# A change to a kernel

A Trainium2 kernel in raw Bass. Each change is traced through the code before it is run; then its result is given, and at the end why.

## The inputs

From the reference program:

~~~python
kernel_name = 'mk_recurrent_d1_jaxref_r8_9545c3'
~~~

The reference program's inputs, by name, type and shape:

~~~text
L0_attn_qkv: float32 [2, 1024, 256]
L0_attn_in_proj: float32 [768, 256]
L0_attn_in_proj_bias: float32 [768]
L0_attn_out_w: float32 [256, 256]
L0_attn_out_b: float32 [256]
L0_attn_alibi_slopes: float32 [16]
L0_ffn_w_norm: float32 [256]
L0_ffn_w_router: float32 [256, 32]
L0_ffn_w_gate: float32 [32, 256, 176]
L0_ffn_w_up: float32 [32, 256, 176]
L0_ffn_w_down: float32 [32, 176, 256]
L0_ffn_sw_gate: float32 [256, 704]
L0_ffn_sw_up: float32 [256, 704]
L0_ffn_sw_down: float32 [704, 256]
L0_ffn_w_shared_gate: float32 [256, 1]
~~~

## The kernel

This version passes the check below. Parts that the changes do not touch are left out, as marked.

~~~python
from contextlib import ExitStack
import concourse.bass as bass
from concourse import mybir
F32 = mybir.dt.float32
F32R = mybir.dt.float32r
BF16 = mybir.dt.bfloat16
I32 = mybir.dt.int32
U32 = mybir.dt.uint32
ALU = mybir.AluOpType
ACT = mybir.ActivationFunctionType
AX_X = mybir.AxisListType.X
P = 128
B, S, D = 2, 1024, 256
T = B * S
NT = T // P
NQ = S // P
KC = D // P
H = 16
DH = D // H
E, TOPK, F, CAP = 32, 4, 176, 128
FE = F // 2
FS = 704
NF = -(-FS // P)
FSZ = [min(P, FS - P * c) for c in range(NF)]
SCALE = float(DH) ** -0.5
# ... lines 26 to 30 left out
UNITS = B * H
SLOTS = 4
# ... lines 33 to 35 left out
BLK = 256
BROWS = 65
O_BANK, AUX = 5, 6
TR, SA, GU, SB, DN = range(5)
# ... lines 40 to 56 left out
DIRECT = UNITS - NQ
def value_order(batch):
# ... lines 59 to 61 left out
    while any(queues.values()):
        c = min((c for c in queues if queues[c]), key=lambda c: (filled[c], -c))
        s, _ = queues[c].pop(0)
# ... lines 65 to 67 left out
def build(nc, x, in_proj, in_b, out_w, out_b, slopes, w_norm, w_router, w_gate, w_up, w_down,
          sw_gate, sw_up, sw_down, w_sg, out):
    ctx = ExitStack()
    with ctx:
        def sb(name, shape, dt=F32):
            return ctx.enter_context(nc.sbuf_tensor(name, shape, dt))
        def sem(name):
            return ctx.enter_context(nc.semaphore(name))
# ... lines 76 to 78 left out
        moe_rows = dram("moe_rows", (T + CAP, D))
        q_parts = dram("q_parts", (3, B * D, S), BF16)
        k_parts = dram("k_parts", (3, B * D, S), BF16)
        q_alibi = dram("q_alibi", (UNITS, 15, S), BF16)
        k_alibi = dram("k_alibi", (UNITS, 15, S), BF16)
        att_rows = dram("att_rows", (B * D, S))
        XN = sb("XN", [P, NT, D])
# ... lines 86 to 88 left out
        XNT = sb("XNT", [P, KC, T])
        XFT = sb("XFT", [P, KC, T])
        SH = XNT[:, :, :].rearrange("p a (t d) -> p (a t) d", d=D)
        ATTS = XN[:, :, :].rearrange("p t d -> p (t d)").rearrange("p (a b s) -> p a b s", b=B, a=KC)
        PROJ = [stf[:, 512 * n:512 * (n + 1)] for n in (0, 1, 4, 5)]
        VS = sb("VS", [P, UNITS, NQ * DH])
        PB = sb("PB", [P, 2, 36 * P])
        pbf = PB[:, :, :].rearrange("p a n -> p (a n)")
        OH = pbf[:, 0:1024].bitcast(BF16).rearrange("p (t k e) -> p t k e", t=NT, k=TOPK)
        PROD = pbf[:, 3072:4096].bitcast(BF16).rearrange("p (t k e) -> p t k e", t=NT, k=TOPK)
# ... lines 99 to 110 stand in the diff
            .rearrange("p (h n c) -> p h n c", h=2, c=CAP)
        MOE = XFT[:, :, :].rearrange("p c n -> p (c n)")
        TANH = [WDS[:, :, :, :].rearrange("p r a d -> p (r a d)")[:, 512 * n:512 * (n + 1)] for n in range(4)]
        TANH += [VS[:, :, :].rearrange("p u n -> p (u n)")[:, 512 * n:512 * (n + 1)] for n in range(4, 8)]
        SWGH = sb("SWGH", [P, KC, FS], F32R)
        SWUH = sb("SWUH", [P, KC, FS], F32R)
        SWGL = sb("SWGL", [P, KC, FS], F32R)
        SWUL = sb("SWUL", [P, KC, FS], F32R)
# ... lines 119 to 125 left out
        IDF = sb("IDF", [P, P])
# ... lines 127 to 131 left out
        SL = sb("SL", [H, 1])
        SLR = sb("SLR", [H, 2])
        SLB = sb("SLB", [H, 3], BF16)
        SLP = sb("SLP", [H, 3])
        vsb = VS[0:H, :, :].rearrange("p u n -> p (u n)").bitcast(BF16).rearrange("p (a s) -> p a s", s=S)
# ... lines 137 to 140 left out
        ET = sb("ET", [P, 2, BLK])
# ... lines 142 to 154 left out
        IOC = sb("IOC", [P, CAP], BF16)
# ... lines 156 to 161 left out
        UL = sb("UL", [P, UNITS])
# ... lines 163 to 170 left out
        VH = sb("VH", [P, 2, NQ, 2 * DH])
        OEV = sb("OEV", [P, SLOTS, 2, P])
        SEL = OEV[:, :, :, :].rearrange("p r t q -> p (r t q)").rearrange("p (k c d) -> p k c d", k=8, c=4)
        XES = sb("XES", [P, 2 * (D + E) + KC * P])
        XE = XES[:, 0:2 * (D + E)].rearrange("p (r d) -> p r d", r=2)
        XET = XES[:, 2 * (D + E):].rearrange("p (c m) -> p c m", c=KC)
# ... lines 177 to 182 stand in the diff
        BREST = VH[0:1, :, :, :].rearrange("p a t d -> p (a t d)")
        BPART = HE[0:1, :, :].rearrange("p a n -> p (a n)").bitcast(BF16)
        ZROW = HS[0:H, 0:2, :].rearrange("p a n -> p (a n)").bitcast(BF16)
# ... lines 186 to 188 left out
        MB = RT[:, :].bitcast(BF16).rearrange("p (t e) -> p t e", e=E)
        QV = [pbf[:, o:o + 512] for o in (4096, 4608, 5120)] + [ET[:, :, :].rearrange("p a n -> p (a n)")]
# ... lines 191 to 193 left out
        XFH = sb("XFH", [P, KC, BLK], F32R)
        XFL = sb("XFL", [P, KC, BLK], F32R)
        SGB = sb("SGB", [P, 2])
        PSB = ctx.enter_context(nc.psum_tensor("PSB", [P, 8, 512], F32))
        psf = PSB[:, :, :].rearrange("p a n -> p (a n)")
# ... lines 199 to 202 left out
        sw_loaded = sem("sw_loaded")
# ... lines 204 to 247 left out
        v_ready = sem("v_ready")
        o_evacuated = sem("o_evacuated")
        o_stored = [sem(f"o_stored{r}") for r in range(SLOTS)]
# ... lines 251 to 257 left out
        aux_ready = [sem(f"aux_ready{b}") for b in range(2)]
        shared_out = sem("shared_out")
        tanh_ready = sem("tanh_ready")
        silu_chain = sem("silu_chain")
        silu_done = sem("silu_done")
        block_ready = sem("block_ready")
        scale_ready = sem("scale_ready")
# ... lines 265 to 270 stand in the diff
        att_loaded = [sem(f"att_loaded{b}") for b in range(B)]
        x_again = [sem(f"x_again{b}") for b in range(B)]
        shared_added = sem("shared_added")
        moe_loaded = [sem(f"moe_loaded{g}") for g in range(NT // 2)]
        fin_gate = sem("fin_gate")
        fin_product = sem("fin_product")
# ... lines 277 to 283 stand in the diff
        stored = sem("stored")
        def bank(n):
            return PSB[:, n % 8, :]
        class Link:
            def __init__(self, eng, semaphore):
                self.eng, self.semaphore, self.n = eng, semaphore, 0
# ... lines 290 to 293 left out
        def values_of(g):
            b, t = 2 * g // NQ, 2 * g % NQ
            return VS[:, b * H:(b + 1) * H, DH * t:DH * (t + 2)].rearrange("p h (a d) -> p a h d", a=2)
        def products_of(n):
            return bank(n).rearrange("p (a h d) -> p a h d", a=2, d=DH)
# ... lines 299 to 301 left out
        def unit(it, k, per=1, add=0):
            return it * (SLOTS * per) + (per * k + add)
        def turn(it, k, n, per=1, add=0):
            return it * (SLOTS // n * per) + (per * (k // n) + add)
        def aux(it, k, a):
            n = AUX_TASKS * k + a
            return n % 2, it * (SLOTS * AUX_TASKS // 2) + n // 2
        def silu_index(k, task):
            return 10 * (k // SLOTS) + 3 * (k % SLOTS) + (0 if k % SLOTS == 3 else {SA: 0, GU: 1, SB: 2}[task])
        def silu(it, k, task):
            return it * 10 + silu_index(k, task)
        def aux_done(it, k, task):
            if task == TR:
# ... lines 315 to 321 stand in the diff
            for k in range(-LEAD, first):
                phase(0, k)
# ... lines 324 to 326 left out
            for k in range(first + SLOTS * turns, UNITS + 1):
                phase(0, k)
        def exists(it, k):
            return not isinstance(it, int) or 0 <= k < UNITS
        def is_last(it, k):
            return isinstance(it, int) and unit(it, k) == UNITS - 1
        block = ctx.enter_context(nc.Block())
        @block.sync
        def _(sp):
            x_t = x.rearrange("b (t p) d -> p (b t) d", p=P)
            for g in range(4):
                sp.dma_start(XN[:, 4 * g:4 * g + 4, :], x_t[:, 4 * g:4 * g + 4, :]).then_inc(x_loaded[g], 16)
# ... lines 339 to 346 left out
            sp.dma_start(WN[:, :], w_norm.partition_broadcast(P)).then_inc(row_loaded, 16)
            sp.dma_start(BR[:, D:2 * D], out_b.rearrange("(a d) -> a d", a=1)).then_inc(row_loaded, 16)
# ... lines 349 to 359 stand in the diff
            sp.wait_ge(slope_rows_ready, 1)
            sp.wait_ge(int_rows_ready, 5)
            for b in range(B):
                qa = q_alibi[b * H:(b + 1) * H, 3:15].rearrange("h (p r) s -> h p r s", r=4)
                ka = k_alibi[b * H:(b + 1) * H, 3:15].rearrange("h (p r) s -> h p r s", r=4)
                for dst, r, src in ((qa, 0, None), (qa, 2, None), (ka, 1, None), (ka, 3, None),
                                    (ka, 0, 0), (ka, 2, 1), (qa, 1, 2), (qa, 3, 3)):
                    source = SROW if src is None else \
                        IROW[:, src:src + 1, :].broadcast_to([H, 3, S])
                    sp.dma_start(dst[:, :, r, :], source).then_inc(alibi_stored, 16)
                sp.dma_start(k_alibi[b * H:(b + 1) * H, 0:3], ONER.unsqueeze(1).broadcast_to([H, 3, S]))\
                    .then_inc(alibi_stored, 16)
                sp.dma_start(q_alibi[b * H:(b + 1) * H, 0:3], ZROW.unsqueeze(1).broadcast_to([H, 3, S]))\
# ... lines 373 to 375 left out
            sp.dma_start(moe_rows[T:T + CAP], XN[:, 0, :]).then_inc(moe_started, 16)
# ... lines 377 to 394 left out
            def load_operand(t, rows, plan, alibi, u_head, u, semaphore):
                one = rows[:, bass.ds(u_head, DH), :]
                for r, part in enumerate(plan):
                    sp.dma_start(t[r * DH:(r + 1) * DH, :], one[part]).then_inc(semaphore, 16)
                sp.dma_start(t[SHIFT:ROWS, :], alibi[bass.ds(u, 1)].rearrange("a r s -> (a r) s"))\
# ... lines 400 to 403 left out
                load_operand(KS[slot], k_parts, (0, 0, 0, 1, 1, 2), k_alibi, u_head, u, stack_loaded[slot])
            def load_stack(u_head, u, slot):
# ... lines 406 to 414 stand in the diff
            for r in range(RING):
                sp.wait_ge(split_stored[r], 16 * len(range(r, 8, RING)))
# ... lines 417 to 421 left out
            load_queries(DH, 1, 1)
            store_parts(11)
            load_keys(DH, 1, 1)
            for n in range(12, 16):
                store_parts(n)
            for u in (2, 3):
                load_stack(u * DH, u, u)
# ... lines 429 to 434 left out
            def phase(it, k):
                if k >= 1 and exists(it, k + 3):
                    hold(sp, p2_ready, unit(it, k, NQ))
                    load_stack(unit(it, k, DH, 3 * DH), unit(it, k, 1, 3), (k + 3) % SLOTS)
                w = k + LEAD
                if exists(it, w - 1) and exists(it, w + 3):
                    bank_, before = aux(it, w - 1, DN)
                    hold(sp, aux_ready[bank_], before + 1)
                    load_expert(unit(it, w, 1, 3), (w + 3) % SLOTS)
                if isinstance(it, int) and k == UNITS - 1:
# ... lines 445 to 449 left out
                if isinstance(it, int) and k == DIRECT + 1:
                    load_again(0)
                if isinstance(it, int) and k == DIRECT + 2:
                    load_again(1)
            def store_shift(it, k):
                hold(sp, c_turned, unit(it, k, 1, 1))
                rows = QS[k % SLOTS]
                for a in range(3):
                    sp.dma_start(rows[SHIFT + a:SHIFT + a + 1, :].rearrange("o (t q) -> o t q", q=P),
                                 CT[NQ * a:NQ * a + NQ, :]).then_inc(c_rows_ready, 16)
            def store_heads(it, k):
                hold(sp, o_evacuated, unit(it, k, 1, 1))
# ... lines 462 to 467 stand in the diff
                    sp.dma_start(rows[:, c:NQ - c:NQ - 1 - 2 * c, :], OEV[32 * c:32 * c + DH, k % SLOTS, :, :])\
                        .then_inc(o_stored[k % SLOTS], 16)
            def load_again(b):
                heads = H if b == 0 else DIRECT
                for r in range(SLOTS):
                    sp.wait_ge(o_stored[r], 64 * (heads // SLOTS + 1))
# ... lines 474 to 484 stand in the diff
                sp.wait_ge(shared_out, 2 * (UNITS // SLOTS) - 2)
                moe_t = moe_rows[0:T].rearrange("(t p) d -> p t d", p=P)
                for g in range(NT // 2):
                    sp.dma_start(MOE[:, 512 * g:512 * (g + 1)].rearrange("p (t d) -> p t d", d=D), moe_t[:, 2 * g:2 * g + 2, :])\
                        .then_inc(moe_loaded[g], 16)
            for r in range(SLOTS):
# ... lines 491 to 502 stand in the diff
                if n >= 8:
                    pe.wait_ge(pro_free[n % 8], n // 8)
# ... lines 505 to 507 left out
            for m in range(4):
                o = begin(W0 + m)
                for a in range(2):
                    for c in range(KC):
                        src = INW[:, 2 * m + a, c * P:(c + 1) * P] if m < 3 else OW[:, a, c * P:(c + 1) * P]
                        ins = pe.transpose(o[:, (2 * a + c) * P:(2 * a + c + 1) * P], src, IDF[:, :])
                ins.then_inc(pro_ready[(W0 + m) % 8], 1)
            def transpose_rows(base, src_t, ready):
                for g in range(8):
                    o = begin(base + g)
                    pe.wait_ge(ready, 2 * g + 2)
                    for a in range(2):
                        for c in range(KC):
                            ins = pe.transpose(o[:, (2 * a + c) * P:(2 * a + c + 1) * P],
                                               src_t[:, 2 * g + a, c * P:(c + 1) * P], IDF[:, :])
# ... lines 523 to 621 left out
            def pass2(it, k, s, ahead):
# ... lines 623 to 631 left out
                else:
                    pe.wait_ge(exp1_done, UNITS * NQ)
# ... lines 634 to 643 left out
            def values(it, k, batch):
                par = k % 2
                if batch == 0:
                    pe.wait_ge(o_evacuated, unit(it, k))
                    pe.wait_ge(v_ready, unit(it, k, 1, 1))
                    pe.wait_ge(c_turned, unit(it, k, 1, 2) if exists(it, k + 1) else UNITS)
# ... lines 650 to 662 left out
            def aux_begin(it, k, task):
                if task >= 2:
                    pe.wait_ge(*aux_done(it, k, task - 2))
                elif k >= 1:
                    pe.wait_ge(*aux_done(it, k - 1, task + AUX_TASKS - 2))
                b, _ = aux(it, k, task)
                return PSB[:, AUX + b, :], aux_ready[b]
            def c_transpose(it, k):
                pe.wait_ge(c_parts_ready, unit(it, k, 1, 1))
                if k >= 2:
                    pe.wait_ge(c_turned, unit(it, k))
                    pe.wait_ge(o_evacuated, unit(it, k, 1, -1))
                pe.transpose(PSB[0:3 * NQ, O_BANK, C_COL:C_COL + P // 2].bitcast(BF16),
                             C3[:, :, :].rearrange("p a t -> p (a t)"), IDB[:, :]).then_inc(c_flipped, 1)
            def expert_transpose(it, k, o, ready):
                pe.wait_ge(xe_loaded[k % 2], turn(it, k, 2, 16, 16))
                for c in range(KC):
                    ins = pe.transpose(o[:, c * P:(c + 1) * P], XE[:, k % 2, c * P:(c + 1) * P], IDF[:, :])
                ins.then_inc(ready, 1)
            def expert_up(it, k, part):
                slot = k % SLOTS
                b, _ = aux(it, k, GU)
                o, ready = PSB[:, AUX + b, :], aux_ready[b]
                if part == 0:
# ... lines 687 to 703 stand in the diff
            def shared(it, k, task, part):
                slot, which = k % SLOTS, 0 if task == SA else 1
                b, _ = aux(it, k, task)
                o, ready = PSB[:, AUX + b, :], aux_ready[b]
                if part == 0:
                    aux_begin(it, k, task)
                if slot < 3:
                    ch = 2 * slot + which
                    m = FSZ[ch]
                    if k == 0 and ch == 0 and part == 0:
                        pe.wait_ge(sw_loaded, 16 * 10)
                        pe.wait_ge(sw_split, 2 * SLOTS)
                    if ch == 0 and part == 0:
                        pe.wait_ge(block_ready, turn(it, k, SLOTS, 2, 2))
                    high, left = (SWUH, SWUL) if part else (SWGH, SWGL)
                    for c in range(KC):
                        for w, v in ((high, XFH), (high, XFL), (left, XFH)):
                            ins = pe.matmul(o[0:m, part * BLK:(part + 1) * BLK], w[:, c, ch * P:ch * P + m],
                                            v[:, c, :], start=(c == 0 and v is XFH and w is high),
                                            stop=(c == KC - 1 and w is left))
                else:
                    if which == 0 and part == 0:
                        pe.wait_ge(silu_done, silu(it, k, GU))
                    for ch in range(3 * part, 3 * part + 3):
# ... lines 728 to 730 left out
                if part:
                    ins.then_inc(ready, 1)
            def project_part(g, c):
                b, o = 2 * g // NQ, PSB[:, PROJECT_BANK[g], :]
                for a in range(2):
                    t = (2 * g + a) % NQ
                    ins = pe.matmul(o[:, a * D:(a + 1) * D], ATTS[:, c, b, t * P:(t + 1) * P], OWT[:, c, :],
                                    start=(c == 0 and a == 0), stop=(c == KC - 1), skip_group_check=True)
                return ins
            def project(g):
                if g == 0:
                    pe.wait_ge(exp1_done, UNITS * NQ)
                    pe.wait_ge(att_loaded[0], 16)
                if g == 1:
                    pe.wait_ge(ye_ready, UNITS)
                    pe.wait_ge(shared_out, 2 * (UNITS // SLOTS))
                if 3 <= g < 7:
                    pe.wait_ge(part_out, g - 2)
                if g == 4:
                    pe.wait_ge(att_loaded[1], 16)
                if g == 7:
                    pe.wait_ge(exp2_done, UNITS * NQ - 1)
                project_part(g, 0)
                add_bias(PSB[:, PROJECT_BANK[g], :], D)
                if g < NT // 4:
# ... lines 756 to 763 stand in the diff
                for s in range(NQ):
                    if exists(it, k + 2):
                        pass1(it, k + 2, s)
# ... lines 767 to 770 left out
                    if s == 1 and exists(it, w - 1):
                        expert_down(it, w - 1, *aux_begin(it, w - 1, DN))
# ... lines 773 to 777 left out
                        shared(it, w, SA, s - 2)
                    if s in (4, 5) and exists(it, w):
# ... lines 780 to 785 stand in the diff
                        project(s - (NQ - 4))
                    if is_last(it, k) and s in (3, 5, 7):
# ... lines 788 to 793 left out
        def _(act):
            def task(n):
                act.wait_ge(pro_ready[n % 8], n // 8 + 1)
                return bank(n)
            def evacuate(n, dst, src):
                act.activation(dst, src, ACT.Copy).then_inc(pro_free[n % 8], 1)
# ... lines 800 to 804 left out
            for m in range(3):
                n = W0 + m
                evacuate(n, WIT[:, :, 2 * m * P:(2 * m + 2) * P].rearrange("p c (a m) -> p a c m", a=2),
                         task(n).rearrange("p (a c m) -> p a c m", a=2, c=KC))
            evacuate(W0 + 3, OWT[:, :, :].rearrange("p c (a m) -> p a c m", a=2),
                     task(W0 + 3).rearrange("p (a c m) -> p a c m", a=2, c=KC))
            def evacuate_rows(base, dst):
                for g in range(8):
                    n = base + g
                    evacuate(n, dst[:, :, 2 * g * P:(2 * g + 2) * P].rearrange("p c (a m) -> p a c m", a=2),
# ... lines 815 to 817 left out
            def router_exponentials():
                act.wait_ge(router_shifted, 1)
                act.activation(LE[:, :, :], LS0[:, :, :], ACT.Exp).then_inc(router_exp, 1)
                act.activation(SGE[:, :], LG[:, :, E], ACT.Tanh, scale=0.5).then_inc(router_exp, 1)
# ... lines 822 to 824 left out
            def qk(b):
                for j in range(8):
                    n, i, m = qk_task(b, j), 8 * b + j, j % 4
                    scale = SCALE if m < 2 else 1.0
# ... lines 829 to 832 left out
                    act.activation(QV[i % RING], o, ACT.Identity, bias=BQS[:, m:m + 1], scale=scale).then_inc(qv_ready, 1)
# ... lines 834 to 846 left out
            o = task(U0)
            for m in range(KC):
                act.activation(VSUM[:, m, :], o[:, B * m:B * m + B], ACT.Identity, bias=BQS[:, 4 + m:5 + m], scale=FLOOR)\
# ... lines 850 to 872 left out
                act.activation(LEX[:, :], LNS[:, :], ACT.Exp).then_inc(seed_exp, 1)
            def aux_task(it, k, a):
# ... lines 875 to 886 stand in the diff
                slot = k % SLOTS
                if slot < 3:
                    tanh_gate(it, k, task_, FSZ[2 * slot + which])
                else:
                    o = aux_task(it, k, task_)
                    t = turn(it, k, SLOTS, 2, which)
                    act.wait_ge(scale_ready, turn(it, k, SLOTS, 1, 1))
                    dst = SH[:, t, :] if isinstance(t, int) else SH[:, bass.ds(t, 1), :].rearrange("p o d -> p (o d)")
                    act.activation(dst, o[:, 0:D], ACT.Copy, scale=SGB[:, which:which + 1]).then_inc(shared_out, 1)
            def weigh(it, k):
                o = aux_task(it, k, DN)
# ... lines 898 to 900 left out
                act.activation(YE[:, k % 2, :], o[:, 0:D], ACT.Copy,
                               scale=XE[:, k % 2, bass.ds(unit(it, k, 1, D), 1)]).then_inc(ye_ready, 1)
            def projected(g):
                act.wait_ge(fin_mm, g + 1)
                act.activation(PROJ[g], PSB[:, PROJECT_BANK[g], :], ACT.Copy, scale=0.5).then_inc(part_out, 1)
            def tanh_sum(g):
                c = slice(512 * g, 512 * (g + 1))
                if g < NT // 2 - 1:
                    act.wait_ge(moe_loaded[g], 16)
                else:
                    act.wait_ge(fin_z, 1)
                if g == NT // 4:
                    act.wait_ge(v_ready, UNITS)
                act.activation(TANH[g], MOE[:, c], ACT.Tanh, scale=0.5).then_inc(fin_e, 1)
            def phase(it, k):
                w = k + LEAD
                for s in range(NQ):
                    if s == 0 and exists(it, w - 1):
                        shared(it, w - 1, SB)
                    if s == 2 and exists(it, w):
                        o = aux_task(it, w, TR)
                        act.activation(XET[:, :, :].rearrange("p c m -> p (c m)"), o[:, 0:D], ACT.Copy)\
                            .then_inc(xet_ready, 1)
# ... lines 924 to 930 stand in the diff
                        exp_seed(it, k + 1)
                    if s == 1 and exists(it, w - 1):
                        weigh(it, w - 1)
                    if s == 1 and exists(it, k + 1) and not (isinstance(it, int) and k == UNITS - 2):
                        exp_seed(it, k + 1)
                    if exists(it, k + 2):
                        exp1(it, k + 2, s)
                    if isinstance(it, int) and k == UNITS - 2 and s >= NQ - 3:
# ... lines 939 to 957 stand in the diff
            def root(stats, n):
                dve.wait_ge(sqrt_ready, n)
                link(dve.reciprocal(stats[:, 2, :], stats[:, 1, :]))
                link(dve.tensor_tensor(stats[:, 3, :], stats[:, 2, :], stats[:, 2, :], ALU.mult))
                link(dve.tensor_tensor(stats[:, 4, :], stats[:, 3, :], stats[:, 0, :], ALU.mult))
                link(dve.tensor_scalar(stats[:, 3, :], stats[:, 4, :], -0.5, 1.5, ALU.mult, ALU.add))
                link(dve.tensor_tensor(stats[:, 5, :], stats[:, 3, :], stats[:, 2, :], ALU.mult))
# ... lines 965 to 977 left out
            dve.tensor_scalar(NRM[:, 0, :], MV[:, :, 1], LN_EPS, None, ALU.add).then_inc(stat_ready, 1)
            dve.wait_ge(stat_ready, 1)
            link(dve.reciprocal(NR2[:, 2, :], NRM[:, 0, :]))
            link(dve.tensor_tensor(NR2[:, 3, :], MV[:, :, 1], NR2[:, 2, :], ALU.mult))
            dve.tensor_scalar(NR2[:, 0, :], NR2[:, 3, :], RMS_EPS, None, ALU.add).then_inc(stat_ready, 1)
# ... lines 983 to 996 left out
            for t in range(NT):
                dve.tensor_scalar(XN[:, t, :], XN[:, t, :], MV[:, t, 0:1], NRM[:, 5, t:t + 1],
                                  ALU.subtract, ALU.mult).then_inc(xn_ready, 1)
# ... lines 1000 to 1005 left out
            for c in range(KC):
                dve.tensor_scalar(RW[:, c, :], RW[:, c, :], WNC[:, c:c + 1], None, ALU.mult).then_inc(router_scaled, 1)
            dve.wait_ge(xn_ready, NT)
            for t in range(NT):
                dve.scalar_tensor_tensor(out=XF[:, t, :], in0=XN[:, t, :], scalar=NR2[:, 5, t:t + 1],
                                         in1=WN[:, :], op0=ALU.mult, op1=ALU.mult).then_inc(xf_ready, 1)
# ... lines 1012 to 1034 left out
            dve.tensor_tensor(MB[:, :, :], PROD[:, :, 0, :], PROD[:, :, 1, :], ALU.add).then_inc(onehot_ready, 1)
# ... lines 1036 to 1061 left out
            def finish_table():
# ... lines 1063 to 1068 left out
                dve.tensor_scalar(table[:, :, 0], TOK[:, :], -1.0, 0.0, ALU.add, ALU.max).then_inc(pro_free[POS0 % 8], 1)
                link(dve.tensor_scalar(DUMP[:, :], TOK[:, :], 0.0, IOP[:, 1:2], ALU.is_equal, ALU.mult))
                link(dve.tensor_tensor(DUMP[:, :], DUMP[:, :], TOK[:, :], ALU.add))
                dve.tensor_scalar(table[:, :, 1], DUMP[:, :], -1.0, None, ALU.add).then_inc(table_ready, 1)
# ... lines 1073 to 1093 left out
            dve.tensor_reduce(TS[:, :, :], XNT[:, :, :].rearrange("p c (b t) -> p c b t", b=B), AX_X, ALU.add)\
# ... lines 1095 to 1112 left out
            def turn_shift(it, k):
                dve.wait_ge(c_flipped, unit(it, k, 1, 1))
                if k >= 1:
# ... lines 1116 to 1122 stand in the diff
                psum = PSB[0:rows, AUX + b, :]
# ... lines 1124 to 1133 stand in the diff
                if slot == 3:
                    return
                ch = 2 * slot + (0 if task_ == SA else 1)
                if ch == 0 and k >= SLOTS:
# ... lines 1138 to 1143 stand in the diff
                dve.wait_ge(o_stored[slot], turn(it, k, SLOTS, 64, 64))
                u = unit(it, k)
                ul = UL[:, u:u + 1] if isinstance(u, int) else UL[:, bass.ds(u, 1)]
                dve.tensor_scalar(OEV[:, slot, :, :], PSB[:, O_BANK, 0:2 * P].rearrange("p (t q) -> p t q", q=P),
                                  ul, None, ALU.add).then_inc(o_evacuated, 1)
            dve.wait_ge(pro_free[U0 % 8], U0 // 8 + 1)
            def gate(g):
                c = slice(512 * g, 512 * (g + 1))
# ... lines 1152 to 1157 stand in the diff
                dve.wait_ge(fin_gate, g + 1)
                dve.scalar_tensor_tensor(out=TANH[g], in0=PSB[:, PROJECT_BANK[g], :], scalar=0.5, in1=MOE[:, c],
# ... lines 1160 to 1174 stand in the diff
                    if exists(it, k + 2):
                        row_max(it, k + 2, s)
                    if s == 0 and exists(it, w - 1):
                        shared(it, w - 1, SB)
                    if s == 0 and exists(it, k - 1):
# ... lines 1180 to 1200 stand in the diff
        @block.gpsimd
        def _(pool):
            link = Link(pool, pool_self)
            link(pool.memset(IDF[:, :], 0.0))
# ... lines 1205 to 1211 left out
            pool.affine_select(out=IDF[:, :], in_=IDF[:, :], compare_op=ALU.not_equal, fill=1.0, base=0,
# ... lines 1213 to 1250 left out
            def chain(it, k):
# ... lines 1252 to 1256 left out
                pool.tensor_scalar(LNS[:, :], lsum.bitcast(I32), LN_SLOPE, LN_BASE, ALU.mult, ALU.add)\
# ... lines 1258 to 1261 left out
                pool.tensor_tensor(cc, NEGM[:, par, :], LNS[:, :], ALU.add).then_inc(c_chain, 1)
                hold(pool, seed_exp, n + 1)
                pool.tensor_tensor(t, lsum, LEX[:, :], ALU.mult).then_inc(c_chain, 1)
                hold(pool, c_chain, unit(it, k, 11, 2))
                pool.tensor_scalar(t, t, -1.0, None, ALU.add).then_inc(c_chain, 1)
                hold(pool, c_chain, unit(it, k, 11, 3))
                pool.tensor_scalar(a, t, -1 / 3, 0.5, ALU.mult, ALU.add).then_inc(c_chain, 1)
                hold(pool, c_chain, unit(it, k, 11, 4))
                pool.tensor_tensor(a, a, t, ALU.mult).then_inc(c_chain, 1)
                hold(pool, c_chain, unit(it, k, 11, 5))
                pool.tensor_scalar(a, a, -1.0, None, ALU.add).then_inc(c_chain, 1)
                hold(pool, c_chain, unit(it, k, 11, 6))
                pool.tensor_tensor(a, a, t, ALU.mult).then_inc(c_chain, 1)
                hold(pool, c_chain, unit(it, k, 11, 7))
                pool.tensor_tensor(cc, cc, a, ALU.add).then_inc(c_chain, 1)
# ... lines 1277 to 1280 left out
                hold(pool, c_chain, unit(it, k, 11, 10))
                pool.tensor_copy(C3[:, 1, :], t).then_inc(c_chain, 1)
# ... lines 1283 to 1292 stand in the diff
                        .then_inc(sw_split, 1)
            for n in range(V0, V0 + 8):
                pool.wait_ge(pro_free[n % 8], n // 8 + 1)
            def sbuf_cols(tile, start, n):
                return tile[:, start:start + n] if isinstance(start, int) else tile[:, bass.ds(start, n)]
            def prepare_values(it, k):
# ... lines 1299 to 1301 left out
                vflat = VS[:, :, :].rearrange("p u n -> p (u n)")
                pool.tensor_copy(VH[:, par, :, 0:DH],
                                 sbuf_cols(vflat, unit(it, k, NQ * DH), NQ * DH)
                                 .rearrange("p (t d) -> p t d", d=DH)).then_inc(v_ready, 1)
            def gather(it, k):
# ... lines 1307 to 1311 left out
                pool.indirect_dma_start(
                    out=XE[:, par, :], out_offset=None, in_=xf_rows,
                    in_offset=bass.IndirectOffsetOnAxis(ap=IDX[:, slot, 0:1].bitcast(U32), axis=0),
                    bounds_check=T - 1, oob_is_err=False).then_inc(xe_loaded[par], 16)
            def copy_block(it, k):
                c0 = turn(it, k, SLOTS, BLK)
                src = XFT[:, :, c0:c0 + BLK] if isinstance(c0, int) else XFT[:, :, bass.ds(c0, BLK)]
# ... lines 1319 to 1325 left out
            def add_shared(it, k):
# ... lines 1327 to 1329 left out
                rows = moe_rows[bass.ds(turn(it, k, SLOTS, BLK, -BLK), BLK), :].rearrange("(t p) d -> p t d", p=P)
                pool.dma_start(rows, tiles, accum_op=ALU.add).then_inc(shared_added, 16)
            def scatter(it, k):
# ... lines 1333 to 1339 left out
                pool.indirect_dma_start(
                    out=moe_rows, out_offset=bass.IndirectOffsetOnAxis(ap=IDX[:, slot, 1:2].bitcast(U32), axis=0),
                    in_=YE[:, par, :], in_offset=None, bounds_check=T + CAP - 1, oob_is_err=True,
                    compute_op=ALU.add).then_inc(moe_added, 16)
# ... lines 1344 to 1349 left out
            def phase(it, k):
# ... lines 1351 to 1363 left out
                if exists(it, w) and w % SLOTS == SLOTS - 1 and exists(it, w + 1):
                    b, before = aux(it, w - 1, SB)
                    hold(pool, aux_ready[b], before + 1)
# ... lines 1367 to 1380 stand in the diff
def kernel(**inputs):
    import numpy as _np
# ... lines 1383 to 1395 left out
~~~

## The check

Each version is built for the chip and then run in the instruction-level simulator with its race detector on. The run must end, and the outputs must be finite and agree with the reference within bounds. A version can fail by a data race, a semaphore race, a deadlock, NaN or inf, wrong values, a read of memory that it has not written, or a refusal by the build. The simulator fills memory that was never written with NaN and refuses most reads of bytes that still belong to an earlier tile.

## Change 1, to the kernel above

~~~diff
--- before.py
+++ after.py
@@ -99,12 +99,11 @@
         IDS = pbf[:, 1024:3072].bitcast(BF16).rearrange("p (t k w e) -> p t k w e", t=NT, k=TOPK, w=2)
         INW = pbf[:, 0:1536].rearrange("p (a d) -> p a d", a=6)
         OW = pbf[:, 1536:2048].rearrange("p (a d) -> p a d", a=2)
-        XAGAIN = (VS[:, :, :].rearrange("p u n -> p (u n)")[:, 0:NQ * D],
-                  SH[:, 0:NQ, :].rearrange("p t d -> p (t d)"))
+        XAGAIN = SH[:, 0:NQ, :].rearrange("p t d -> p (t d)")
         QS = [STACKS[:, r, :] for r in range(SLOTS)]
         KS = [STACKS[:, SLOTS + r, :] for r in range(SLOTS)]
-        WG = [sb(f"WG{r}", [P, KC, F]) for r in range(SLOTS)]
-        WU = [sb(f"WU{r}", [P, KC, F]) for r in range(SLOTS)]
+        WGU = [sb(f"WGU{r}", [P, KC, 2 * F]) for r in range(SLOTS)]
+        STAGE = [[WGU[r][:, a, :] for r in range(SLOTS)] for a in range(2)]
         WDS = sb("WDS", [P, SLOTS, 2, D])
         WD = [WDS[0:FE, r] for r in range(SLOTS)]
         PLACE = WDS[:, :, :, :].rearrange("p r a d -> p (r a d)").bitcast(BF16)\
@@ -177,6 +176,7 @@
         IDX = sb("IDX", [P, SLOTS, 2], I32)
         RT = sb("RT", [P, BLK])
         HE = sb("HE", [FE, 2, CAP])
+        HN = sb("HN", [CAP, F])
         HS = sb("HS", [P, NF, BLK])
         YE = sb("YE", [P, 2, D])
         BR = YE[0:1, :, :].rearrange("p a d -> p (a d)")
@@ -265,6 +265,8 @@
         idx_ready = sem("idx_ready")
         xe_loaded = [sem(f"xe_loaded{r}") for r in range(2)]
         xet_ready = sem("xet_ready")
+        he_flipped = sem("he_flipped")
+        he_ready = sem("he_ready")
         ye_ready = sem("ye_ready")
         moe_added = sem("moe_added")
         ye_free = sem("ye_free")
@@ -277,7 +279,7 @@
         fin_mm = sem("fin_mm")
         part_out = sem("part_out")
         fin_early = sem("fin_early")
-        early_product = sem("early_product")
+        last_rows = [sem(f"last_rows{c}") for c in range(4)]
         fin_z = sem("fin_z")
         fin_e = sem("fin_e")
         fin_out = sem("fin_out")
@@ -315,7 +317,9 @@
                 return xet_ready, unit(it, k, 1, 1)
             if task == DN:
                 return ye_ready, unit(it, k, 1, 1)
-            if task != GU and k % SLOTS == 3:
+            if task == GU:
+                return he_ready, unit(it, k, 1, 1)
+            if k % SLOTS == 3:
                 return shared_out, turn(it, k, SLOTS, 2, 1 if task == SA else 2)
             return silu_done, silu(it, k, task) + 1
         def phases(eng, phase, first=2, turns=UNITS // SLOTS - 1):
@@ -349,11 +353,10 @@
             sp.dma_start(BR[:, 0:D], in_b[2 * D:3 * D].rearrange("(a d) -> a d", a=1)).then_inc(row_loaded, 16)
             sp.dma_start(BQK[:, :], in_b.rearrange("(m p) -> p m", p=P),
                          allow_slow_non_contiguous=True).then_inc(row_loaded, 16)
-            for w, places in ((sw_gate, WG), (sw_up, WU)):
+            for w, places in ((sw_gate, STAGE[0]), (sw_up, STAGE[1])):
                 for r in range(SLOTS):
                     a, f0 = r // 2, r % 2 * (FS // 2)
-                    sp.dma_start(places[r][:, :, :].rearrange("p a f -> p (a f)"),
-                                 w[a * P:(a + 1) * P, f0:f0 + FS // 2]).then_inc(sw_loaded, 16)
+                    sp.dma_start(places[r], w[a * P:(a + 1) * P, f0:f0 + FS // 2]).then_inc(sw_loaded, 16)
             sp.dma_start(SWD[:, 0:NF - 1, :], sw_down[0:P * (NF - 1), :].rearrange("(a p) d -> p a d", p=P))\
                 .then_inc(sw_loaded, 16)
             sp.dma_start(SWD[0:FSZ[-1], NF - 1, :], sw_down[P * (NF - 1):FS, :]).then_inc(sw_loaded, 16)
@@ -406,9 +409,9 @@
                 load_queries(u_head, u, slot)
                 load_keys(u_head, u, slot)
             def load_expert(u, slot):
-                sp.dma_start(WG[slot][:, :, :], w_gate[bass.ds(u, 1)].rearrange("o (a p) f -> p (o a) f", p=P))\
+                sp.dma_start(WGU[slot][:, :, 0:F], w_gate[bass.ds(u, 1)].rearrange("o (a p) f -> p (o a) f", p=P))\
                     .then_inc(expert_loaded[slot], 16)
-                sp.dma_start(WU[slot][:, :, :], w_up[bass.ds(u, 1)].rearrange("o (a p) f -> p (o a) f", p=P))\
+                sp.dma_start(WGU[slot][:, :, F:2 * F], w_up[bass.ds(u, 1)].rearrange("o (a p) f -> p (o a) f", p=P))\
                     .then_inc(expert_loaded[slot], 16)
                 sp.dma_start(WD[slot][:, :, :], w_down[bass.ds(u, 1)].rearrange("o (a p) d -> p (o a) d", p=FE))\
                     .then_inc(expert_loaded[slot], 16)
@@ -462,6 +465,11 @@
                 if isinstance(it, int) and k >= DIRECT:
                     d0 = (k - DIRECT) * DH
                     rows = ATTS[d0:d0 + DH, 1, 1, :].rearrange("d (t q) -> d t q", q=P)
+                    if k == UNITS - 1:
+                        for c in (0, 2):
+                            sp.dma_start(rows[:, c:NQ - c:NQ - 1 - 2 * c, :], OEV[32 * c:32 * c + DH, k % SLOTS, :, :])\
+                                .then_inc(last_rows[c], 16)
+                        return
                 else:
                     rows = att_rows[bass.ds(unit(it, k, DH), DH), :].rearrange("d (t q) -> d t q", q=P)
                 for c in range(4):
@@ -474,11 +482,11 @@
                 if b == 0:
                     sp.wait_ge(moe_started, 32)
                     sp.dma_start(ATTS[:, :, 0, :], att_rows[0:D].rearrange("(a p) t -> p a t", p=P)).then_inc(att_loaded[0], 16)
-                    sp.wait_ge(v_ready, H)
+                    sp.dma_start(out[0], x[0]).then_inc(x_again[0], 16)
                 else:
                     sp.dma_start(ATTS[:, 0, 1, :], att_rows[D:D + P]).then_inc(att_loaded[1], 16)
                     sp.wait_ge(shared_added, 16 * (UNITS // SLOTS // 2))
-                sp.dma_start(XAGAIN[b].rearrange("p (t d) -> p t d", d=D), x_t[:, NQ * b:NQ * b + NQ, :]).then_inc(x_again[b], 16)
+                    sp.dma_start(XAGAIN.rearrange("p (t d) -> p t d", d=D), x_t[:, NQ:2 * NQ, :]).then_inc(x_again[1], 16)
             def load_experts_sum():
                 sp.wait_ge(moe_added, 16 * UNITS)
                 sp.wait_ge(shared_added, 16 * (UNITS // SLOTS - 1))
@@ -491,12 +499,13 @@
                 sp.sem_inc(o_stored[r], 64)
             phases(sp, phase, 1, UNITS // SLOTS - 2)
             out_t = out.rearrange("b (t p) d -> p (b t) d", p=P)
-            late = XAGAIN[1].rearrange("p (t d) -> p t d", d=D)
+            late = XAGAIN.rearrange("p (t d) -> p t d", d=D)
             for g in range(NT // 4, NT // 2):
                 t = 2 * g - NQ
                 sp.wait_ge(fin_out, g - NT // 4 + 1)
                 sp.dma_start(out_t[:, 2 * g:2 * g + 2, :], late[:, t:t + 2, :]).then_inc(stored, 16)
             sp.wait_ge(stored, 16 * (NT // 2))
+            sp.wait_ge(x_again[0], 16)
         @block.tensor
         def _(pe):
             def begin(n):
@@ -687,17 +696,20 @@
                     aux_begin(it, k, GU)
                     pe.wait_ge(expert_loaded[slot], turn(it, k, SLOTS, 48, 48))
                     pe.wait_ge(xet_ready, unit(it, k, 1, 1))
-                w = WU[slot] if part else WG[slot]
-                for f in range(2):
-                    for c in range(KC):
-                        ins = pe.matmul(o[0:FE, (2 * part + f) * P:(2 * part + f + 1) * P],
-                                        w[:, c, f * FE:(f + 1) * FE], XET[:, c, :],
-                                        start=(c == 0), stop=(c == KC - 1))
+                ins = pe.matmul(o[:, 0:2 * F], XET[:, part, :], WGU[slot][:, part, :],
+                                start=(part == 0), stop=(part == KC - 1))
                 if part:
                     ins.then_inc(ready, 1)
+            def hidden_transpose(it, k):
+                b, _ = aux(it, k, GU)
+                o = PSB[:, AUX + b, :]
+                pe.wait_ge(silu_done, silu(it, k, GU) + 1)
+                for f in range(2):
+                    ins = pe.transpose(o[0:FE, f * P:(f + 1) * P], HN[:, f * FE:(f + 1) * FE], IDF[:, :])
+                ins.then_inc(he_flipped, 1)
             def expert_down(it, k, o, ready):
                 slot = k % SLOTS
-                pe.wait_ge(silu_done, silu(it, k, GU) + 1)
+                pe.wait_ge(he_ready, unit(it, k, 1, 1))
                 for f in range(2):
                     ins = pe.matmul(o[:, 0:D], HE[:, f, :], WD[slot][:, f, :], start=(f == 0), stop=(f == 1))
                 ins.then_inc(ready, 1)
@@ -756,8 +768,12 @@
                     project_part(g, 1).then_inc(fin_mm, 1)
             def project_last(g):
                 if g == NT // 4:
-                    for r in range(SLOTS):
+                    for r in range(SLOTS - 1):
                         pe.wait_ge(o_stored[r], 64 * (UNITS // SLOTS + 1))
+                    pe.wait_ge(o_stored[SLOTS - 1], 64 * (UNITS // SLOTS))
+                t = 2 * g % NQ
+                for c in (min(t, NQ - 1 - t), min(t + 1, NQ - 2 - t)):
+                    pe.wait_ge(last_rows[c], 16)
                 project_part(g, 1).then_inc(fin_mm, 1)
             def phase(it, k):
                 w = k + LEAD
@@ -780,6 +796,8 @@
                         expert_up(it, w, s - 4)
                     if s == 5 and exists(it, k + 1):
                         c_transpose(it, k + 1)
+                    if s == 7 and exists(it, w):
+                        hidden_transpose(it, w)
                     if s in (6, 7) and exists(it, w):
                         shared(it, w, SB, s - 6)
                     if isinstance(it, int) and k == UNITS - 2 and s >= NQ - 4:
@@ -875,12 +893,12 @@
                 b, before = aux(it, k, a)
                 act.wait_ge(aux_ready[b], before + 1)
                 return PSB[:, AUX + b, :]
-            def tanh_gate(it, k, task_, rows):
+            def tanh_gate(it, k, task_, rows, cols=BLK):
                 z = silu_index(k, task_)
                 o = aux_task(it, k, task_)
                 if z >= 2:
                     act.wait_ge(silu_done, silu(it, k, task_) - 1)
-                act.activation(ET[0:rows, z % 2, :], o[0:rows, 0:BLK], ACT.Tanh, scale=0.5)\
+                act.activation(ET[0:rows, z % 2, 0:cols], o[0:rows, 0:cols], ACT.Tanh, scale=0.5)\
                     .then_inc(tanh_ready, 1)
             def shared(it, k, task_):
                 which = 0 if task_ == SA else 1
@@ -924,7 +942,7 @@
                     if s == 4 and exists(it, w):
                         shared(it, w, SA)
                     if s == 6 and exists(it, w):
-                        tanh_gate(it, w, GU, FE)
+                        tanh_gate(it, w, GU, CAP, F)
                     if exists(it, k):
                         exp2(it, k, s, exists(it, k + 2))
                     if s == 0 and isinstance(it, int) and k == UNITS - 2:
@@ -939,19 +957,17 @@
                         projected(s - (NQ - 3))
                     if isinstance(it, int) and k == UNITS - 1 and s == 0:
                         projected(3)
-                    if isinstance(it, int) and k == UNITS - 1 and s == NQ - 2:
-                        for g in range(2):
-                            tanh_sum(g)
-                    if isinstance(it, int) and k == UNITS - 1 and s == NQ - 1:
-                        for g in range(2, NT // 2 - 1):
+                    if isinstance(it, int) and k == UNITS - 1:
+                        for g in ((0,), (), (1,), (2,), (), (3,), (4,), (5, 6))[s]:
                             tanh_sum(g)
             phases(act, phase)
             tanh_sum(NT // 2 - 1)
-            early = XAGAIN[0].rearrange("p (t d) -> p t d", d=D)
-            out_t = out.rearrange("b (t p) d -> p (b t) d", p=P)
-            for g in range(NT // 4):
-                act.wait_ge(fin_early, g + 1)
-                act.dma_start(out_t[:, 2 * g:2 * g + 2, :], early[:, 2 * g:2 * g + 2, :]).then_inc(stored, 16)
+            act.wait_ge(o_evacuated, UNITS)
+            d0 = (UNITS - 1 - DIRECT) * DH
+            rows = ATTS[d0:d0 + DH, 1, 1, :].rearrange("d (t q) -> d t q", q=P)
+            for c in (1, 3):
+                act.dma_start(rows[:, c:NQ - c:NQ - 1 - 2 * c, :], OEV[32 * c:32 * c + DH, (UNITS - 1) % SLOTS, :, :])\
+                    .then_inc(last_rows[c], 16)
         @block.vector
         def _(dve):
             link = Link(dve, dve_self)
@@ -1116,7 +1132,7 @@
                     dve.wait_ge(c_rows_ready, unit(it, k, 48))
                 dve.tensor_copy(CT[:, :], PSB[0:3 * NQ, O_BANK, C_COL:C_COL + P // 2].bitcast(BF16))\
                     .then_inc(c_turned, 1)
-            def silu_up(it, k, task_, dst, rows):
+            def silu_up(it, k, task_, dst, rows, cols=BLK):
                 b, _ = aux(it, k, task_)
                 z = silu_index(k, task_)
                 n = silu(it, k, task_)
@@ -1124,10 +1140,10 @@
                 if not (isinstance(n, int) and n == 0):
                     dve.wait_ge(silu_done, n)
                 dve.wait_ge(tanh_ready, n + 1)
-                dve.scalar_tensor_tensor(out=RT[0:rows, :], in0=ET[0:rows, z % 2, :], scalar=1.0,
-                                         in1=psum[:, 0:BLK], op0=ALU.add, op1=ALU.mult).then_inc(silu_chain, 1)
+                dve.scalar_tensor_tensor(out=RT[0:rows, 0:cols], in0=ET[0:rows, z % 2, 0:cols], scalar=1.0,
+                                         in1=psum[:, 0:cols], op0=ALU.add, op1=ALU.mult).then_inc(silu_chain, 1)
                 dve.wait_ge(silu_chain, n + 1)
-                dve.scalar_tensor_tensor(out=dst, in0=RT[0:rows, :], scalar=0.5, in1=psum[:, BLK:2 * BLK],
+                dve.scalar_tensor_tensor(out=dst, in0=RT[0:rows, 0:cols], scalar=0.5, in1=psum[:, cols:2 * cols],
                                          op0=ALU.mult, op1=ALU.mult).then_inc(silu_done, 1)
             def shared(it, k, task_):
                 slot = k % SLOTS
@@ -1138,6 +1154,13 @@
                     b, before = aux(it, k - 1, SB)
                     dve.wait_ge(aux_ready[b], before + 1)
                 silu_up(it, k, task_, HS[0:FSZ[ch], ch, :], FSZ[ch])
+            def hidden_turned(it, k):
+                b, _ = aux(it, k, GU)
+                dve.wait_ge(he_flipped, unit(it, k, 1, 1))
+                if exists(it, k - 1):
+                    down, before = aux(it, k - 1, DN)
+                    dve.wait_ge(aux_ready[down], before + 1)
+                dve.tensor_copy(HE[:, :, :].rearrange("p f c -> p (f c)"), PSB[0:FE, AUX + b, 0:2 * P]).then_inc(he_ready, 1)
             def evacuate_heads(it, k):
                 slot = k % SLOTS
                 dve.wait_ge(pv_done, unit(it, k, 2, 2))
@@ -1152,6 +1175,14 @@
                 dve.wait_ge(fin_e, g + 1)
                 dve.scalar_tensor_tensor(out=MOE[:, c], in0=TANH[g], scalar=1.0, in1=MOE[:, c],
                                          op0=ALU.add, op1=ALU.mult).then_inc(fin_gate, 1)
+            def last_sum():
+                c = slice(512 * (NT // 2 - 1), 512 * (NT // 2))
+                dve.wait_ge(moe_loaded[NT // 2 - 1], 16)
+                dve.tensor_tensor(MOE[:, c], MOE[:, c], SH.rearrange("p t d -> p (t d)")[:, c], ALU.add).then_inc(fin_z, 1)
+            def early_product(g):
+                dve.wait_ge(part_out, g + 1)
+                dve.wait_ge(fin_gate, g + 1)
+                dve.tensor_tensor(TANH[g], PROJ[g], MOE[:, 512 * g:512 * (g + 1)], ALU.mult).then_inc(fin_early, 1)
             def product(g):
                 c = slice(512 * g, 512 * (g + 1))
                 dve.wait_ge(fin_mm, g + 1)
@@ -1160,15 +1191,15 @@
                                          op0=ALU.mult, op1=ALU.mult).then_inc(fin_product, 1)
             def add_input(g):
                 n = g - NT // 4
-                x_late = XAGAIN[1][:, 512 * n:512 * (n + 1)]
+                x_late = XAGAIN[:, 512 * n:512 * (n + 1)]
                 dve.wait_ge(x_again[1], 16)
                 dve.wait_ge(fin_product, n + 1)
                 dve.tensor_tensor(x_late, x_late, TANH[g], ALU.add).then_inc(fin_out, 1)
             def phase(it, k):
                 w = k + LEAD
                 for s in range(NQ):
-                    if s == 1 and isinstance(it, int) and k == UNITS:
-                        for g in range(2):
+                    if isinstance(it, int) and k == UNITS and s == 1:
+                        for g in (4, 5):
                             gate(g)
                     if s > 0 and exists(it, k):
                         clamp(it, k, s - 1)
@@ -1180,21 +1211,26 @@
                         clamp(it, k - 1, NQ - 1)
                     if s == 3 and exists(it, k - 1):
                         evacuate_heads(it, k - 1)
+                    if isinstance(it, int) and k == UNITS - 1 and s >= 3:
+                        if s == 4:
+                            last_sum()
+                        else:
+                            gate((0, 0, 1, 2, 3)[s - 3])
                     if s == 4 and exists(it, w):
                         shared(it, w, SA)
                     if s == 5 and exists(it, k + 1):
                         turn_shift(it, k + 1)
                     if s == 6 and exists(it, w):
-                        if exists(it, w - 1):
-                            b, before = aux(it, w - 1, DN)
-                            dve.wait_ge(aux_ready[b], before + 1)
-                        silu_up(it, w, GU, HE[:, :, :].rearrange("p f c -> p (f c)"), FE)
+                        if w >= 1:
+                            dve.wait_ge(he_flipped, unit(it, w))
+                        silu_up(it, w, GU, HN[:, :], CAP, F)
+                    if s == 7 and exists(it, w):
+                        hidden_turned(it, w)
             phases(dve, phase)
-            c = slice(512 * (NT // 2 - 1), 512 * (NT // 2))
-            dve.wait_ge(moe_loaded[NT // 2 - 1], 16)
-            dve.tensor_tensor(MOE[:, c], MOE[:, c], SH.rearrange("p t d -> p (t d)")[:, c], ALU.add).then_inc(fin_z, 1)
-            for g in range(2, NT // 2):
+            for g in range(6, NT // 2):
                 gate(g)
+            for g in range(NT // 4):
+                early_product(g)
             for g in range(NT // 4, NT // 2):
                 product(g)
                 add_input(g)
@@ -1283,10 +1319,10 @@
                 hold(pool, c_chain, unit(it, k, 11, 11))
                 pool.tensor_tensor(C3[:, 2, :], t, C3[:, 1, :], ALU.subtract).then_inc(c_parts_ready, 1)
             pool.wait_ge(sw_loaded, 16 * 10)
-            for places, high, left in ((WG, SWGH, SWGL), (WU, SWUH, SWUL)):
+            for places, high, left in ((STAGE[0], SWGH, SWGL), (STAGE[1], SWUH, SWUL)):
                 for r in range(SLOTS):
                     a, f0 = r // 2, r % 2 * (FS // 2)
-                    w = places[r][:, :, :].rearrange("p a f -> p (a f)")
+                    w = places[r]
                     h = high[:, a, f0:f0 + FS // 2]
                     link(pool.tensor_copy(h, w))
                     pool.tensor_tensor(left[:, a, f0:f0 + FS // 2], w, h.bitcast(F32), ALU.subtract)\
@@ -1367,14 +1403,11 @@
                     copy_block(it, w + 1)
             phases(pool, phase, 1)
             pool.wait_ge(x_again[0], 16)
+            out_t = out.rearrange("b (t p) d -> p (b t) d", p=P)
             for g in range(NT // 4):
-                c = slice(512 * g, 512 * (g + 1))
-                x_early = XAGAIN[0][:, c]
-                pool.wait_ge(part_out, g + 1)
-                pool.wait_ge(fin_gate, g + 1)
-                pool.tensor_tensor(TANH[g], PROJ[g], MOE[:, c], ALU.mult).then_inc(early_product, 1)
-                pool.wait_ge(early_product, g + 1)
-                pool.tensor_tensor(x_early, x_early, TANH[g], ALU.add).then_inc(fin_early, 1)
+                pool.wait_ge(fin_early, g + 1)
+                pool.dma_start(out_t[:, 2 * g:2 * g + 2, :], TANH[g].rearrange("p (t d) -> p t d", d=D), accum_op=ALU.add)\
+                    .then_inc(stored, 16)
 _INS = ['L0_attn_qkv', 'L0_attn_in_proj', 'L0_attn_in_proj_bias', 'L0_attn_out_w', 'L0_attn_out_b',
         'L0_attn_alibi_slopes', 'L0_ffn_w_norm', 'L0_ffn_w_router', 'L0_ffn_w_gate', 'L0_ffn_w_up',
         'L0_ffn_w_down', 'L0_ffn_sw_gate', 'L0_ffn_sw_up', 'L0_ffn_sw_down', 'L0_ffn_w_shared_gate']
~~~

### Trace

1. Hunks in order.
   - XAGAIN shrinks to `SH[:, 0:NQ, :]`. WG and WU become WGU [P,2,352], with STAGE views.
   - HN [128,176] is new, as are semaphores he_flipped and he_ready. `early_product` becomes last_rows[0..3].
   - `aux_done(GU)` returns he_ready.
   - SP: staging and expert loads go to WGU. store_heads splits unit 31. load_again(0) copies x[0] to out[0]. A final x_again[0] wait is added.
   - PE: expert_up is one matmul per part, hidden_transpose is new, and expert_down and project_last wait on other semaphores.
   - ACT: `cols` for GU, tanh_sum spread over phase 31, two tail stores.
   - DVE: `cols`, hidden_turned, last_sum, early_product, gates moved.
   - Pool: STAGE, and accumulating output DMAs.

2. Does staging still fit? `WGU[r][:, a, :]` has 352 columns and FS//2 = 352. Gate data is in row 0 and up data in row 1 of each slot; Pool reads `w = places[r]` from the same views. WGU takes 4·2·352·4 = 11264 B, equal to WG plus WU. HN adds 704 B; the full total cannot be formed. The wait before the first load_expert is left out. Each load_expert already overwrote both WG[slot] and WU[slot], now exactly WGU[slot].

3. expert_up. For part c, stationary `XET[:, part, :]` is [128,128] and moving `WGU[slot][:, part, :]` is [128,352]. The output is token by (gate | up), 352 fp32 = 1408 B, within one 2 KiB bank. Part 0 starts and part 1 stops. Does anything clear the bank between them? SA, GU, SB are n = 5k+1, 5k+2, 5k+3, so neighbours alternate banks 6 and 7, and SB starts only at s=6. The group is intact.

4. SiLU for GU. ACT reads `o[0:128, 0:176]` and writes ET[.., 0:176]. DVE computes (tanh+1)*gate into RT[.., 0:176], waits `silu_chain`, then multiplies by `psum[:, 176:352]` into HN. Each DVE instruction has one PSUM tensor input, which is legal.

5. Reuse of HN. For w=0 there is no wait and no earlier reader. For w=1 DVE waits `he_flipped` >= 1, put up by the second transpose of unit 0; w=31 waits 31. PE matmuls complete in order, so both transposes have read HN.

6. Transposes into the same bank. hidden_transpose waits `silu_done, silu(it,k,GU)+1`, which follows DVE's last read; DVE had waited tanh_ready, so ACT's read is over too. Input [128,88] with IDF gives [88,128] twice, columns 0..255. hidden_turned waits he_flipped w+1 and copies 256 columns to HE, whose layout [FE,2,CAP] matches f-major order and WD's `(a p)` split with p=88.

7. Can HE be overwritten under expert_down(w-1)? `exists(it, k-1)` leads to a wait on aux_ready of DN for w-1. For w=0 it is skipped with no predecessor. The down matmul waits he_ready w+1. The next user of the GU bank is DN (n+2), and aux_begin waits aux_done(GU) = he_ready. TR of k+1 waits SB, and SA of k+1 waits DN. No two engines share the bank unordered.

8. Does the new PE wait close a cycle? PE at s=7 waits for DVE's s=6 silu_up. That needs ACT's s=6 tanh_gate, which needs aux_ready from PE's s=5, already issued. DVE's s=7 row_max precedes hidden_turned and needs pass1 of s=7, which PE issues before hidden_transpose. The printed lines give no cycle.

9. Weight reuse. load_expert(w+3) fills slot (w-1)%4 after aux_ready of DN for w-1; PE issued and completed expert_up(w-1) before it. WGU is free.

10. End of kernel, counts. Slot 3 of o_stored gets the initial 64 plus units 3,7,...,27, seven times 64: 512. project_last waits 64·8 = 512 there and 576 on the others. DVE's evacuation of unit 31 also wants 64·7+64 = 512. load_again(1) wants 448. All reachable.

11. last_rows. c=0 covers tiles 0,7; c=1 has 1,6; c=2 has 2,5; c=3 has 3,4. project_last g=4 (t=0) waits c 0,1; g=5 (t=2) waits 2,3; g=6 (t=4) waits 3,2; g=7 (t=6) waits 1,0. Each semaphore carries one DMA. SP writes 0 and 2 after o_evacuated 32; ACT writes 1 and 3 after `o_evacuated, UNITS`. d0 = 7·16 = 112 on both sides.

12. Tail order on ACT: tanh_sum(7) waits fin_z, set by last_sum in DVE phase 31 s=4, then o_evacuated 32 from DVE phase 32 s=3. DVE phase 32 s=1 runs gates 4 and 5, needing fin_e 5 and 6 from ACT phase 31 s=6 and s=7. Gates run 0 (s=3), 1, 2, 3 (s=5..7), 4, 5, 6, 7; tanh_sum runs 0, 1, 2, 3, 4, 5, 6, 7. The counters match the indices.

13. Does ACT block too early? tanh_sum(0) at phase 31 s=0 waits moe_loaded[0], which needs moe_added 512. Scatter 31 needs ye_ready 32, from weigh(31). project(1) in phase 30 also waits ye_ready UNITS, so weigh(31) precedes phase 31. The Pool scatter position and SP's call site are left out. In the printed lines scatter input depends on no phase 31 ACT work.

14. TANH[0..3] lie in WDS, last read by down(31), whose aux_ready ACT took in weigh(31). TANH[4..7] lie in VS columns 2048 up, and g=4 waits v_ready 32. last_sum reads SH tiles 14 and 15, written by ACT before weigh(31), the root of moe_added 512; the x_again[1] load touches tiles 0..7 only.

15. The removed `v_ready, H` wait guarded x in VS; nothing is loaded there now. XAGAIN[1]'s place keeps its shared_added wait of 64.

16. Output batch 0. The plain DMA writes out[0]; Pool waits `x_again[0], 16`, the full count, before any accumulate. The Trainium skill's DMA page says a write landing between an accumulate's read and write is lost; here the plain write has landed, and the four accumulates cover disjoint tiles 2g, 2g+1. Accumulation is issued from GpSimd, as that page demands. Source TANH[g] is ready at fin_early g+1, after DVE waited part_out and fin_gate. PROJ carries 0.5, and (tanh+1)·sum times it is the old formula.

17. `stored` receives four Pool and four SP DMAs, 128 = 16·8. SP waits for that total only.

18. Weighing: no fault follows from the printed lines. The riskiest access is the accumulate onto out[0], closed by `pool.wait_ge(x_again[0], 16)`; next is the reused GU bank, closed by he_ready. Remaining doubt lies in unseen SP and Pool phase order and the SBUF total. The forecast is a pass.

Verdict before the run: it passes the check (chance of passing: 82 in 100).

### Result

The version failed with a semaphore race.

~~~text
SemaphoreRace: SP (I-760) increments semaphore 230:stored from 64 to 80 and is not ordered after Pool (I-5163)'s wait for it >= 64, which can be met by Pool (I-5143) (incremented it to 16), Pool (I-5145) (incremented it to 32), Pool (I-5147) (incremented it to 48), Pool (I-5149) (incremented it to 64) and also by Pool (I-5145) (incremented it to 32), Pool (I-5147) (incremented it to 48), Pool (I-5149) (incremented it to 64) and this update: on hardware the wait may pass after either.
~~~

## Trying a fix

Pool's I-5143, I-5145, I-5147 and I-5149 raise `stored` from 0 to 64: the four accumulating stores of batch 0, 16 each, which the change moved from ACT to Pool. SP's I-760 raises it from 64 to 80, one of its four batch 1 stores. Pool's I-5163 waits for 64, yet no printed Pool line waits on `stored`; likely the build adds this wait for Pool's own DMAs. Nothing orders SP's stores after that wait or after all four Pool stores, so three Pool increments plus one from SP also make 64. SP's total of 128 cures only SP's own wait. Pool's stores need a semaphore that nobody else raises. Ordering SP behind Pool would serialise the two halves. No other printed Pool DMA shares its semaphore with another engine.

~~~diff
--- before.py
+++ after.py
@@ -285,4 +285,5 @@
         fin_out = sem("fin_out")
         stored = sem("stored")
+        early_stored = sem("early_stored")
         def bank(n):
             return PSB[:, n % 8, :]
@@ -505,5 +506,6 @@
                 sp.wait_ge(fin_out, g - NT // 4 + 1)
                 sp.dma_start(out_t[:, 2 * g:2 * g + 2, :], late[:, t:t + 2, :]).then_inc(stored, 16)
-            sp.wait_ge(stored, 16 * (NT // 2))
+            sp.wait_ge(stored, 16 * (NT // 4))
+            sp.wait_ge(early_stored, 16 * (NT // 4))
             sp.wait_ge(x_again[0], 16)
         @block.tensor
@@ -1408,5 +1410,5 @@
                 pool.wait_ge(fin_early, g + 1)
                 pool.dma_start(out_t[:, 2 * g:2 * g + 2, :], TANH[g].rearrange("p (t d) -> p t d", d=D), accum_op=ALU.add)\
-                    .then_inc(stored, 16)
+                    .then_inc(early_stored, 16)
 _INS = ['L0_attn_qkv', 'L0_attn_in_proj', 'L0_attn_in_proj_bias', 'L0_attn_out_w', 'L0_attn_out_b',
         'L0_attn_alibi_slopes', 'L0_ffn_w_norm', 'L0_ffn_w_router', 'L0_ffn_w_gate', 'L0_ffn_w_up',
~~~

Pool's four stores alone bring `early_stored` to 64, and SP's four alone bring `stored` to 64, so a wait for 64 on either counts every increment there is. SP still waits for both before it ends, and no order of work changes. The patch needs one more semaphore; number 230 in the message leaves room below 256 unless some are reserved. The fault came at the very end, so little can be hidden behind it except wrong values. Chance of passing: 88 in 100.

The patched version passed the check.

The pass confirms that separating Pool's increments from SP's clears the race, and it shows no second fault; the patched version was not run on a chip. The patch cures the fault: SP still waits for all eight stores, 64 on each semaphore, with no order added between the halves. It gives up one more semaphore. That the build adds Pool's I-5163 remains an inference, since no printed line holds that wait. No other printed place needs mending.

## Why change 1 failed

The deciding rule: an increment that a wait for at least a count did not count makes no semaphore race with that wait when it is ordered after that wait, or after the increments that the wait counted. SP's stores wait for `fin_out`, which gives neither order. The Trainium skill's DMA page has the same danger: DMAs in flight on one semaphore can fill each other's count.

Before the change `stored` was raised by ACT and SP, and the one printed wait on it took the full total; no Pool DMA touched it. On a chip the Pool wait could pass early, but SP's `sp.wait_ge(stored, 16 * (NT // 2))` still needed all 128. Whether harm follows depends on what the unprinted wait guards.

The trace in hindsight. Step 17 is true as written but stopped short: "`stored` receives four Pool and four SP DMAs, 128 = 16·8. SP waits for that total only." The sum is right, but the waits were taken from the kernel's text alone, and the message shows one more on Pool. The shared semaphore was visible: SP's `.then_inc(stored, 16)` follows `fin_out`, Pool's follows `fin_early`, and nothing printed orders one group after the other, so a count of 64 does not say whose stores are done.

Moving four DMAs to Pool's queue was the new fact, and step 16 looked only at their data. In the printed lines `xe_loaded`, `moe_added` and `shared_added`, which Pool's DMAs raise, get no increment from another engine, and the patched version leaves them as they are.

Step 18 built on that gap: its forecast of a pass was wrong, and its remaining doubts leave out the shared semaphore. The recounts in steps 10, 11 and 12 hold.

To carry over. When a change moves DMAs to the Pool queue, check whether their completion semaphore is also raised by unordered DMAs of another engine; a wait for Pool's share can then be met by the other's increments, even where the kernel's own wait is for the full total.
